# A change to a kernel

A Trainium2 kernel in Tile for eight cores. Each change is traced through the code before it is run; then its result is given, and at the end why.

## The inputs

From the reference program:

~~~python
kernel_name = 'mk_vit_tower_cls_d1_tok_img768_r4_d9675c'
~~~

The reference program's inputs, by name, type and shape, before any split over the cores:

~~~text
x: bfloat16 [128, 3, 64, 64]
cls_tok: bfloat16 [1, 1, 192]
L0_tok_proj_weight: bfloat16 [192, 3, 32, 32]
L0_tok_proj_bias: bfloat16 [192]
L0_tok_pinv: bfloat16 [256, 1024]
L0_attn_w_qkv: bfloat16 [192, 576]
L0_attn_b_qkv: bfloat16 [576]
L0_attn_w_out: bfloat16 [192, 192]
L0_attn_b_out: bfloat16 [192]
L0_ffn_in_weight: bfloat16 [768, 192]
L0_ffn_in_bias: bfloat16 [768]
L0_ffn_out_weight: bfloat16 [768, 192]
~~~

## The kernel

This version passes the check below. Lines that stand in the diff are not repeated here, as marked.

~~~python
import numpy as np
import ml_dtypes
from concourse import bass, mybir
from concourse.libnrt import (
    PhysicalAddress,
    get_dma_mask_from_physical,
    logical_to_physical_core_id,
)
F32 = mybir.dt.float32
BF = mybir.dt.bfloat16
ACTF = mybir.ActivationFunctionType
ALU = mybir.AluOpType
AX = mybir.AxisListType
ENG = mybir.EngineType
def input_shard_spec():
    return {
        "x": (("core_a", "core_b", "hbm"), None, None, None),
# ... lines 18 to 24 stand in the diff
        for par in range(2):
            q = 32 * j + 16 * par
# ... lines 27 to 35 stand in the diff
    out = outs[0]
    x = ins["x"]
    proj, pinv = ins["L0_tok_proj_weight"], ins["L0_tok_pinv"]
    V, S, P_, T = nc.vector, nc.scalar, nc.gpsimd, nc.tensor
    tab = nc.inline_tensor(_tables(), name="ktab")
# ... lines 41 to 49 stand in the diff
        def mmb():
            return pm.tile([128, 1024], BF, name="mm")
        wall = cp.tile([128, 8, 3, 48], BF, name="wall")
        wmine = cp.tile([128, 3, 48], BF, name="wmine")
        fin = [cp.tile([128 if t < 2 else 16, 192], BF, name=f"fin{t}") for t in range(3)]
        allt = [tc.dram_tile([8, 8, 16, 192], BF, name=f"all{t}") for t in range(2)]
        allc = tc.dram_tile([8, 16, 192], BF, name="allc")
        with (
            tc.collective(
                replica_groups=[list(range(8))],
                shared_outs=[wall[:], allt[0][:], allt[1][:], allc[:]],
                sems=3,
            ) as cc,
            tc.manual_schedule(engines=None),
        ):
            s_w, s_0, s_1 = cc.sems
            S.preload_act_table_set("natural_log_exp_and_others")
            pinv_sb = cp.tile([128, 1024], BF, name="pinv_sb")
            proj_sb = cp.tile([72, 2, 1024], BF, name="proj_sb")
            for hh in range(2):
                cs = slice(512 * hh, 512 * hh + 512)
                nc.sync.dma_start(out=pinv_sb[:, cs], in_=pinv[:, cs])
                nc.sync.dma_start(
                    out=proj_sb[:, :, cs],
                    in_=proj[:, :, :, :].rearrange("e c h w -> (e c) (h w)").rearrange("(k p) o -> p k o", k=2)[:, :, cs],
# ... lines 75 to 139 stand in the diff
            def pinv_t(hh):
                pt = mmb()
                for o in range(4):
                    T.transpose(pt[:, 128 * o : 128 * o + 128], pinv_sb[:, 512 * hh + 128 * o : 512 * hh + 128 * o + 128], ident[:])
                V.tensor_copy(out=pinvT[:, 4 * hh : 4 * hh + 4, :], in_=pt[:, 0:512].rearrange("p (o n) -> p o n", o=4))
            def proj_t(o0, n, copy):
                pt = mmb()
                for o in range(n):
                    for k in range(2):
                        T.transpose(
                            pt[:, 144 * o + 72 * k : 144 * o + 72 * k + 72],
                            proj_sb[:, k, 128 * (o0 + o) : 128 * (o0 + o) + 128],
# ... lines 152 to 167 stand in the diff
                base = arm.logical - me
                near, far = [], []
                for r in range(8):
                    ph = logical_to_physical_core_id(base + r, 0, trn_type="TRN2")
                    pa = PhysicalAddress.from_phys(ph)
                    m = get_dma_mask_from_physical(arm.pa.phys, ph)
                    d = bass.Dst(wall[:, me], rid=pa.rid, pnc=pa.pnc, write_sem=s_w.sem)
                    (near if m == 0xFFFF else far).append((m, d))
                fm = far[0][0]
                cc.remote_dma_fused(
                    [
                        bass.RemoteDMATransfer(dma_engine_mask=fm, srcs=[wmine[:]], dsts=[d for _, d in far]),
# ... lines 180 to 202 stand in the diff
                mv = wp.tile([128, 2], F32, name="mv")
                V.bn_aggr(out=mv[0:n], in_=st[0:n])
                return mv
            def ln_rstd(mv, n):
                lt = wp.tile([128, 1], F32, name="lt")
                S.activation(lt[0:n], mv[0:n, 1:2], ACTF.Ln, bias=eps[0:n])
# ... lines 209 to 214 stand in the diff
                    out=z[0:n], in0=src, scalar1=mv[0:n, 0:1], scalar2=rs[0:n, 0:1],
                    op0=ALU.subtract, op1=ALU.mult,
                )
                return z
            def z_transpose(z, n):
                pt = mmb()
                for k in range(2):
                    T.transpose(pt[0:96, n * k : n * k + n], z[0:n, 96 * k : 96 * k + 96], ident[0:n, 0:n])
# ... lines 223 to 319 stand in the diff
                    V.tensor_reduce(out=mx[:, j, :], in_=scj, axis=AX.X, op=ALU.max)
                    T.matmul(
                        scj, lhsT=negid[:], rhs=mx[:, j, :].unsqueeze(2).to_broadcast([128, 8, 17]),
                        start=False, stop=True, skip_group_check=True,
                    )
                    scr = sc[j][:, 0:136].rearrange("p (g r t) -> p g r t", g=4, r=2)
                    S.activation(
                        pr[t][:, :, 32 * j : 32 * j + 32].rearrange("p g (r t) -> p g r t", r=2),
                        scr[:, :, :, t : 16 + t], ACTF.Exp, scale=0.25,
                    )
                    S.activation(pr[t][:, :, 96 + 2 * j : 98 + 2 * j], scr[:, :, :, 16 * (1 - t)], ACTF.Exp, scale=0.25)
            def context(t):
                pt = mmb()
# ... lines 333 to 339 stand in the diff
                S.activation(ls[:], sm[0:96, 0:272], ACTF.Ln)
                rc = wp.tile([96, 272], F32, name="rc")
                S.activation(rc[:], ls[:], ACTF.Exp, scale=-1.0)
                cx = mmt()
                for h in range(2):
                    T.matmul(
                        cx[0:96, 136 * h : 136 * h + 136],
                        lhsT=vcls[:, 96 * h : 96 * h + 96],
                        rhs=pT[:, 8 * h : 8 * h + 8, :].rearrange("p b s -> p (b s)"),
                        start=h == 0, stop=False, skip_group_check=True,
                    )
                for b8 in range(8):
                    for h in range(2):
                        for j in range(3):
                            T.matmul(
                                cx[32 * j : 32 * j + 32, 136 * h + 17 * b8 : 136 * h + 17 * b8 + 17],
                                lhsT=v2[32 * j : 32 * j + 32, 8 * t + b8, h, :],
                                rhs=pT[32 * j : 32 * j + 32, 8 * h + b8, :],
                                start=False, stop=(b8 == 7 and h == 1), tile_position=(32 * j, 32 * j),
                                skip_group_check=True,
                            )
                V.tensor_tensor(
                    out=ctxT[0:96, :, 136 * t : 136 * t + 136].rearrange("p h (s b) -> p h b s", b=8),
                    in0=cx[0:96, 0:272].rearrange("p (h b s) -> p h b s", h=2, b=8),
# ... lines 364 to 392 stand in the diff
                    hp = mmt()
                    for i in range(3):
                        hc = 3 * g + i
                        for k in range(2):
                            T.matmul(
                                hp[:, n * i : n * i + n],
                                lhsT=w1T[kk(k), k, hc : hc + 763 : 6], rhs=z2T[kk(k), k, o : o + n],
                                start=k == 0, stop=k == 1,
                            )
                    S.activation(
                        gT[:, 3 * g : 3 * g + 3, o : o + n], hp[:, 0 : 3 * n].rearrange("p (i n) -> p i n", i=3), ACTF.Gelu
# ... lines 404 to 413 stand in the diff
                dst = allc[me] if t == 2 else allt[t][me].rearrange("b s e -> s b e")
                ph = logical_to_physical_core_id(base, 0, trn_type="TRN2")
                pa = PhysicalAddress.from_phys(ph)
                cc.remote_dma_fused(
                    [
                        bass.RemoteDMATransfer(
                            dma_engine_mask=get_dma_mask_from_physical(arm.pa.phys, ph),
                            srcs=[fin[t][:]],
                            dsts=[bass.Dst(dst, rid=pa.rid, pnc=pa.pnc, write_sem=sem.sem)],
                        )
                    ]
                )
            TOT = 16 * 4 + 8 * 4
# ... lines 427 to 458 stand in the diff
            norm2(0, mv0, rs0)
            mv1 = outproj(1)
            rs1 = rstd_pool(mv1, 128)
            hidden(0, 128)
            mv2 = outproj(2)
            rs2 = rstd_pool(mv2, 16)
# ... lines 465 to 475 stand in the diff
            for arm in tc.SwitchCoreId([ENG.Pool, ENG.SP, ENG.Activation], n=128):
                send(arm, 1, s_1)
                send(arm, 2, s_1)
                if arm.logical % 8 == 0:
                    cc.wait_inc(s_1, 2 * TOT, acquire=[allt[1][:], allc[:]])
                    store(1, nc.sync, 0, 4)
                    store(1, nc.scalar, 4, 8)
                    nc.sync.dma_start(out=out[:, 0, :].rearrange("(r b) e -> b r e", r=8), in_=allc[:].rearrange("r b e -> b r e"))
~~~

## The check

Each version is built for the chip and then run in the instruction-level simulator with its race detector on. The run must end, and the outputs must be finite and agree with the reference within bounds. A version can fail by a data race, a semaphore race, a deadlock, NaN or inf, wrong values, a read of memory that it has not written, or a refusal by the build. The simulator fills memory that was never written with NaN and refuses most reads of bytes that still belong to an earlier tile. Tile gives a tile its slot at its first write; tiles of one tag take their slots in the order in which the code first writes them, while other ready work may be reordered; a deadlock over slots is found when the kernel is built. The race detector takes semaphore waits and drains, with what follows from them, as order. Queue order serves between TensorE's matmuls and transposes, except in the row-tile case below; on another engine it does not order a compute instruction's write after an earlier compute instruction's read, whatever the distance. It also counts as data races, when nothing orders them, two engines on one PSUM bank and 32-partition quadrant, reads included; two matmuls from different row tiles of one tiling mode into one bank and quadrant; and two Pool instructions in which different Q7 cores both read or both write the same 16 partitions, the cores being counted from each operand's start partition. A wait on an engine's compute instruction covers its earlier compute instructions. Most reads of SBUF or PSUM bytes last written under another tensor's name are refused, padding included.

## Change 1, to the kernel above

~~~diff
--- before.py
+++ after.py
@@ -18,7 +18,7 @@
         "L0_tok_proj_weight": (("core_a", "core_b"), None, None, None),
         "L0_tok_pinv": ("hbm", None),
     }
-TW = 96 + 192 + 2
+TW = 96 + 192 + 384
 def _tables():
     t = np.zeros((128, TW), np.float32)
     for j in range(3):
@@ -27,9 +27,9 @@
             t[q : q + 16, q : q + 16] = 1
             t[96 + 2 * j + par, q : q + 16] = 1
             for h in range(2):
-                c = 96 + 96 * h + q
-                t[96 + 2 * j + par, c : c + 16] = 1
-            t[q : q + 16, 288 + par] = 1
+                c = 96 * h + q
+                t[96 + 2 * j + par, 96 + c : 96 + c + 16] = 1
+                t[:, 288 + 192 * par + c : 288 + 192 * par + c + 16] = 1
     return t.astype(ml_dtypes.bfloat16)
 def kernel(tc, ins, outs):
     nc = tc.nc
@@ -41,9 +41,8 @@
     with (
         tc.sbuf_pool(name="c", bufs=1) as cp,
         tc.sbuf_pool(name="w", bufs=2) as wp,
-        tc.psum_pool(name="pb", bufs=3) as pb,
-        tc.psum_pool(name="ph", bufs=1) as ph_,
-        tc.psum_pool(name="pm", bufs=4) as pm,
+        tc.psum_pool(name="pt", bufs=1) as pt_,
+        tc.psum_pool(name="pm", bufs=5) as pm,
     ):
         def mmt():
             return pm.tile([128, 512], F32, name="mm")
@@ -75,65 +74,79 @@
                 )
             x_sb = cp.tile([128, 3, 512], BF, name="x_sb")
             for ph in range(2):
-                for t in range(2):
-                    nc.sync.dma_start(
-                        out=x_sb[64 * ph + 32 * t : 64 * ph + 32 * t + 32],
-                        in_=x[8 * t : 8 * t + 8, :, :, :]
-                        .rearrange("b c (i g p) w -> g i b c (p w)", i=4, g=2)[ph],
-                    )
+                nc.sync.dma_start(
+                    out=x_sb[64 * ph : 64 * ph + 64],
+                    in_=x[:, :, :, :].rearrange("b c (i g p) w -> g i b c (p w)", i=4, g=2)[ph],
+                )
+            w1_sb = cp.tile([128, 6, 192], BF, name="w1_sb")
+            nc.sync.dma_start(out=w1_sb[:], in_=ins["L0_ffn_in_weight"][:, :].rearrange("(p k) n -> p k n", k=6))
             wqkv = cp.tile([97, 2, 576], BF, name="wqkv")
             nc.sync.dma_start(out=wqkv[0:96], in_=ins["L0_attn_w_qkv"][:, :].rearrange("(k p) n -> p k n", p=96))
-            w1_sb = cp.tile([128, 6, 192], BF, name="w1_sb")
-            nc.sync.dma_start(out=w1_sb[:], in_=ins["L0_ffn_in_weight"][:, :].rearrange("(p k) n -> p k n", k=6))
             wo = cp.tile([97, 2, 192], BF, name="wo")
-            nc.sync.dma_start(out=wo[0:96], in_=ins["L0_attn_w_out"][:, :].rearrange("(k p) n -> p k n", p=96))
             w2 = cp.tile([128, 6, 192], BF, name="w2")
-            nc.sync.dma_start(out=w2[:], in_=ins["L0_ffn_out_weight"][:, :].rearrange("(p k) n -> p k n", k=6))
             w1T = cp.tile([97, 2, 768], BF, name="w1T")
-            warm = cp.tile([128, 512], BF, name="warm")
+            warm = cp.tile([128, 256], BF, name="warm")
             V.memset(warm[:], 0.0)
-            ones = cp.tile([128, 128], BF, name="ones")
-            V.memset(ones[:], 1.0)
             ident = cp.tile([128, 128], BF, name="ident")
             P_.memset(ident[:], 0.0)
             P_.affine_select(
                 out=ident[:], in_=ident[:], compare_op=ALU.not_equal, fill=1.0, base=0,
                 pattern=[[-1, 128]], channel_multiplier=1,
             )
-            cls16 = cp.tile([16, 192], BF, name="cls16")
-            P_.dma_start(out=cls16[:], in_=ins["cls_tok"][0, :, :].to_broadcast([16, 192]))
+            cls = cp.tile([128, 192], BF, name="cls")
+            V.memset(cls[:], 0.0)
+            P_.dma_start(out=cls[0:16, :], in_=ins["cls_tok"][0, :, :].to_broadcast([16, 192]))
             rpb = cp.tile([128, 192], BF, name="rpb")
             V.memset(rpb[:], 0.0)
             P_.dma_start(out=rpb[0:1, :], in_=ins["L0_tok_proj_bias"][:].unsqueeze(0))
             P_.dma_start(out=wqkv[96:97, 1, :], in_=ins["L0_attn_b_qkv"][:].unsqueeze(0))
             ktab = cp.tile([128, TW], BF, name="ktab_sb")
             P_.dma_start(out=ktab[:], in_=tab[:, :])
+            P_.dma_start(out=w1T[96:97, 1, :], in_=ins["L0_ffn_in_bias"][:].unsqueeze(0))
             P_.dma_start(out=wo[96:97, 1, :], in_=ins["L0_attn_b_out"][:].unsqueeze(0))
-            P_.dma_start(out=w1T[96:97, 1, :], in_=ins["L0_ffn_in_bias"][:].unsqueeze(0))
             onesx = ktab[:, 0:96]
             maskv = ktab[96:128, 96:288]
+            mk = ktab[0:97, 288:672].rearrange("p (r n) -> p r n", r=2)
+            nhalf = cp.tile([128, 1], F32, name="nhalf")
+            V.memset(nhalf[:], -0.5)
             eps = cp.tile([128, 1], F32, name="eps")
             V.memset(eps[:], 1e-5)
-            zT = cp.tile([97, 2, 528], BF, name="zT")
+            ones = cp.tile([128, 128], BF, name="ones")
+            V.memset(ones[:], 1.0)
+            zT = cp.tile([97, 2, 640], BF, name="zT")
+            zTc = cp.tile([97, 2, 16], BF, name="zTc")
             ctxT = cp.tile([97, 2, 272], BF, name="ctxT")
             z2T = cp.tile([97, 2, 272], BF, name="z2T")
-            V.memset(zT[96:97, 1, :], 1.0)
+            zgaps = zT[:].rearrange("p k (g n) -> p k g n", n=128)[:, :, 0:5:2]
+            for k in range(2):
+                V.memset(zgaps[:, k], 0.0)
+            V.memset(zT[96:97, 1, 128:256], 1.0)
+            V.memset(zT[96:97, 1, 384:512], 1.0)
+            V.memset(zTc[96:97, 1, :], 1.0)
             V.memset(ctxT[96:97, 1, :], 1.0)
             V.memset(z2T[96:97, 1, :], 1.0)
-            qT = cp.tile([96, 2, 2, 32, 8], BF, name="qT")
+            qT = cp.tile([96, 2, 512], BF, name="qT")
+            kT = cp.tile([96, 2, 2, 34, 8], BF, name="kT")
+            v2 = cp.tile([96, 16, 2, 32], BF, name="v2")
             pr = [cp.tile([128, 4, 128], BF, name=f"pr{t}") for t in range(2)]
             vcls = cp.tile([128, 192], BF, name="vcls")
-            P_.memset(qT[:, :, :, 17:32, :], 0.0)
+            P_.memset(qT[:, :, 0:120], 0.0)
+            P_.memset(qT[:, :, 392:512], 0.0)
             for t in range(2):
                 P_.memset(pr[t][:, :, 96:128], 0.0)
             P_.memset(vcls[0:96, :], 0.0)
             negid = cp.tile([128, 128], BF, name="negid")
-            P_.tensor_scalar(out=negid[:], in0=ident[:], scalar1=-1.0, scalar2=None, op0=ALU.mult)
-            mask = cp.tile([128, 2], F32, name="mask")
-            wt = ph_.tile([128, 512], F32, name="wt")
+            P_.memset(negid[:], 0.0)
+            P_.affine_select(
+                out=negid[:], in_=negid[:], compare_op=ALU.not_equal, fill=-1.0, base=0,
+                pattern=[[-1, 128]], channel_multiplier=1,
+            )
+            wt = pt_.tile([128, 512], F32, name="wt")
+            tp = [pt_.tile([128, 512], F32, name=f"tp{t}") for t in range(2)]
+            res = [tp[0][:, 0:192], tp[1][:, 0:192], tp[1][0:16, 192:384]]
             def heat(n):
                 for i in range(n):
-                    T.matmul(wt[:, 0:256], lhsT=warm[:, 0:128], rhs=warm[:, 0:256], start=True, stop=True)
+                    T.matmul(wt[:, 0:256], lhsT=warm[:, 0:128], rhs=warm[:], start=True, stop=True)
             heat(10)
             pinvT = cp.tile([128, 8, 128], BF, name="pinvT")
             projT = cp.tile([128, 8, 144], BF, name="projT")
@@ -152,16 +165,22 @@
                             ident[0:72, 0:72],
                         )
                 copy(out=projT[:, o0 : o0 + n, :], in_=pt[:, 0 : 144 * n].rearrange("p (o n) -> p o n", o=n))
-            def fold(o0, n):
-                for o in range(o0, o0 + n):
-                    T.matmul(wps[:, 0:144], lhsT=pinvT[:, o, :], rhs=projT[:, o, :], start=o == 0, stop=o == 7)
             pinv_t(0)
             proj_t(0, 4, S.copy)
             pinv_t(1)
             proj_t(4, 2, V.tensor_copy)
             proj_t(6, 2, S.copy)
+            xo = cp.tile([128, 3, 4, 128], BF, name="xo")
+            def x_order(c, copy):
+                copy(
+                    out=xo[:, c].rearrange("p j (r q) -> p j r q", r=8),
+                    in_=x_sb[:, c, :].rearrange("p (r j q) -> p j r q", r=8, j=4),
+                )
+            x_order(0, V.tensor_copy)
+            x_order(2, S.copy)
             wps = mmt()
-            fold(0, 8)
+            for o in range(8):
+                T.matmul(wps[:, 0:144], lhsT=pinvT[:, o, :], rhs=projT[:, o, :], start=o == 0, stop=o == 7)
             V.tensor_copy(out=wmine[:], in_=wps[:, 0:144].rearrange("p (e c) -> p c e", c=3))
             for arm in tc.SwitchCoreId([ENG.Pool], n=128):
                 me = arm.logical % 8
@@ -180,23 +199,21 @@
                         bass.RemoteDMATransfer(dma_engine_mask=0xFFFF & ~fm, srcs=[wmine[:]], dsts=[d for _, d in near]),
                     ]
                 )
-            xT = cp.tile([128, 3, 512], BF, name="xT")
-            xo = cp.tile([128, 3, 4, 128], BF, name="xo")
-            for c in range(3):
-                xoc = xo[:, c].rearrange("p j (r q) -> p j r q", r=8)
-                xic = x_sb[:, c, :].rearrange("p (r j q) -> p j r q", r=8, j=4)
-                V.tensor_copy(out=xoc, in_=xic)
-            heat(6)
-            for c in range(3):
+            V.memset(wo[0:1, 0, 0:1], 0.0)
+            V.memset(w2[0:1, 0, 0:1], 0.0)
+            nc.sync.dma_start(out=wo[0:96], in_=ins["L0_attn_w_out"][:, :].rearrange("(k p) n -> p k n", p=96))
+            nc.sync.dma_start(out=w2[:], in_=ins["L0_ffn_out_weight"][:, :].rearrange("(p k) n -> p k n", k=6))
+            xT = cp.tile([128, 3, 2, 256], BF, name="xT")
+            x_order(1, V.tensor_copy)
+            heat(4)
+            for c in (0, 2, 1):
                 pt = mmb()
                 for j in range(4):
                     T.transpose(pt[:, 128 * j : 128 * j + 128], xo[:, c, j, :], ident[:])
-                src = pt[:, 0:512].rearrange("p (j g b) -> p j g b", j=4, b=8)
-                dst = xT[:, c, :].rearrange("p (g j b) -> p j g b", j=4, b=8)
-                if c == 1:
-                    V.tensor_copy(out=dst, in_=src)
-                else:
-                    S.copy(out=dst, in_=src)
+                src = pt[:, 0:512].rearrange("p (j g t b) -> p t j g b", j=4, t=2, b=8)
+                for t in range(2):
+                    dst = xT[:, c, t, :].rearrange("p (g j b) -> p j g b", j=4, b=8)
+                    (S.copy if c == 2 else V.tensor_copy)(out=dst, in_=src[:, t])
             def ln_stats(src, n):
                 st = wp.tile([128, 6], F32, name="st")
                 V.bn_stats(out=st[0:n], in_=src)
@@ -209,6 +226,12 @@
                 rs = wp.tile([128, 1], F32, name="rs")
                 S.activation(rs[0:n], lt[0:n], ACTF.Exp, scale=-0.5)
                 return rs
+            def rstd_pool(mv, n):
+                rs = wp.tile([128, 1], F32, name="rs")
+                ve = wp.tile([128, 1], F32, name="lt")
+                V.tensor_scalar(out=ve[0:n], in0=mv[0:n, 1:2], scalar1=1e-5, scalar2=None, op0=ALU.add)
+                P_.tensor_tensor(out=rs[0:n], in0=ve[0:n], in1=nhalf[0:n], op=ALU.pow)
+                return rs
             def ln_apply(src, mv, rs, n):
                 z = wp.tile([128, 192], BF, name="z")
                 V.tensor_scalar(
@@ -223,97 +246,114 @@
                 return pt[0:96, 0 : 2 * n].rearrange("p (k n) -> p k n", k=2)
             def kk(k):
                 return slice(0, 97) if k else slice(0, 96)
-            mv = ln_stats(cls16[:], 16)
+            mv = ln_stats(cls[0:16], 16)
             rs = ln_rstd(mv, 16)
-            zc = ln_apply(cls16[:], mv, rs, 16)
-            V.tensor_copy(out=mask[:], in_=ktab[:, 288:290])
-            def cls_vals():
-                V.tensor_copy(out=zT[0:96, :, 256:272], in_=z_transpose(zc, 16))
+            zc = ln_apply(cls[0:16], mv, rs, 16)
+            wkm = cp.tile([97, 2, 2, 192], BF, name="wkm")
+            for k in range(2):
+                P_.tensor_tensor(
+                    out=wkm[kk(k), k], in0=wqkv[kk(k), k, 192:384].unsqueeze(1).to_broadcast([97 if k else 96, 2, 192]),
+                    in1=mk[kk(k)], op=ALU.mult,
+                )
+            def w1_transpose(k, copy):
+                pt = mmb()
+                for h in range(6):
+                    T.transpose(pt[0:96, 128 * h : 128 * h + 128], w1_sb[:, h, 96 * k : 96 * k + 96], ident[:])
+                copy(
+                    out=w1T[0:96, k, :].rearrange("p (n h) -> p h n", h=6),
+                    in_=pt[0:96, 0:768].rearrange("p (h n) -> p h n", h=6),
+                )
+            w1_transpose(0, S.copy)
+            heat(3)
+            cc.wait_inc(s_w, 64, acquire=[wall[:]])
+            def tokens(t):
+                T.matmul(res[t], lhsT=ones[:], rhs=rpb[:], start=True, stop=False, skip_group_check=True)
+                for ck in range(6):
+                    c, ph = ck // 2, ck % 2
+                    T.matmul(
+                        res[t].rearrange("p (a e) -> p a e", a=4),
+                        lhsT=xT[:, c, t, 128 * ph : 128 * ph + 128],
+                        rhs=wall[:].rearrange("p (a h) c e -> p a h c e", h=2)[:, :, ph, c, :],
+                        start=False, stop=ck == 5, skip_group_check=True,
+                    )
+            def cls_rows():
+                T.matmul(res[2], lhsT=ident[:, 0:16], rhs=cls[:], start=False, stop=True, skip_group_check=True)
+                V.tensor_copy(out=zTc[0:96], in_=z_transpose(zc, 16))
+                cp_ = mmt()
+                for g in range(6):
+                    for k in range(2):
+                        w = wqkv[kk(k), k, 96 * g : 96 * g + 96] if g < 2 else wkm[kk(k), k, g % 2, 96 * (g // 2 - 1) : 96 * (g // 2)]
+                        T.matmul(cp_[0:96, 16 * g : 16 * g + 16], lhsT=w, rhs=zTc[kk(k), k, :], start=k == 0, stop=k == 1)
                 vcp = mmt()
                 for k in range(2):
                     T.matmul(
                         vcp[96:128, 0:192],
-                        lhsT=zT[kk(k), k, 256:257].to_broadcast([97 if k else 96, 32]),
+                        lhsT=zTc[kk(k), k, 0:1].to_broadcast([97 if k else 96, 32]),
                         rhs=wqkv[kk(k), k, 384:576],
                         start=k == 0, stop=k == 1, tile_position=(0, 96),
                     )
+                V.tensor_copy(out=qT[:, :, 248:264], in_=cp_[0:96, 0:32].rearrange("p (h n) -> p h n", h=2))
+                V.tensor_copy(
+                    out=kT[:, :, :, 16:18, :].rearrange("p h r s b -> p (h r) (s b)"),
+                    in_=cp_[0:96, 32:96].rearrange("p (g n) -> p g n", g=4),
+                )
                 V.tensor_tensor(out=vcls[96:128, :], in0=vcp[96:128, 0:192], in1=maskv, op=ALU.mult)
-            def w1_transpose(k):
-                pt = mmb()
-                for h in range(6):
-                    T.transpose(pt[0:96, 128 * h : 128 * h + 128], w1_sb[:, h, 96 * k : 96 * k + 96], ident[:])
-                S.copy(
-                    out=w1T[0:96, k, :].rearrange("p (n h) -> p h n", h=6),
-                    in_=pt[0:96, 0:768].rearrange("p (h n) -> p h n", h=6),
-                )
-            cc.wait_inc(s_w, 64, acquire=[wall[:]])
-            h1 = [cp.tile([128, 192], F32, name=f"h1_{t}") for t in range(2)]
-            kT = cp.tile([96, 2, 2, 2, 17, 8], BF, name="kT")
-            v2 = cp.tile([96, 16, 2, 32], BF, name="v2")
-            def tokens(t):
-                tp = mmt()
-                T.matmul(tp[:, 0:192], lhsT=ones[:, 0:128], rhs=rpb[:], start=True, stop=False)
-                for ck in range(6):
-                    c, ph = ck // 2, ck % 2
-                    T.matmul(
-                        tp[:, 0:192].rearrange("p (a e) -> p a e", a=4),
-                        lhsT=xT[:, c, 256 * ph + 128 * t : 256 * ph + 128 * t + 128],
-                        rhs=wall[:].rearrange("p (a h) c e -> p a h c e", h=2)[:, :, ph, c, :],
-                        start=False, stop=ck == 5,
-                    )
-                return tp
             def z_store(t, z):
-                ztv = z_transpose(z, 128)
-                V.tensor_copy(out=zT[0:96, :, 128 + 144 * t : 256 + 144 * t], in_=ztv)
-                S.copy(out=zT[0:96, :, 400 * t : 400 * t + 128], in_=ztv)
+                V.tensor_copy(out=zT[0:96, :, 128 + 256 * t : 256 + 256 * t], in_=z_transpose(z, 128))
             def qk(t):
-                rhs = lambda k: zT[kk(k), k, 128 + 136 * t : 264 + 136 * t]
-                def proj_to(p, o, c0):
+                sl = slice(18, 34) if t else slice(0, 16)
+                def to(p, o, w):
                     for k in range(2):
-                        T.matmul(p[0:96, o : o + 136], lhsT=wqkv[kk(k), k, c0 : c0 + 96], rhs=rhs(k), start=k == 0, stop=k == 1)
-                qp, k0, k1 = mmt(), mmt(), mmt()
+                        T.matmul(
+                            p[0:96, o : o + 128], lhsT=w(k), rhs=zT[kk(k), k, 128 + 256 * t : 256 + 256 * t],
+                            start=k == 0, stop=k == 1,
+                        )
+                kps = []
                 for h in range(2):
-                    proj_to(qp, 136 * h, 96 * h)
-                proj_to(k0, 0, 192)
-                proj_to(k1, 0, 288)
-                S.copy(out=qT[:, :, t, 0:17, :], in_=qp[0:96, 0:272].rearrange("p (h s b) -> p h s b", h=2, b=8))
-                for h, kp in ((0, k0), (1, k1)):
+                    kp = mmt()
                     for par in range(2):
-                        dst, src = kT[:, h, t, par, :, :], kp[0:96, 0:136].rearrange("p (s b) -> p s b", b=8)
-                        if h:
-                            S.mul(out=dst, in_=src, mul=mask[0:96, par : par + 1])
-                        else:
-                            V.tensor_scalar(out=dst, in0=src, scalar1=mask[0:96, par : par + 1], scalar2=None, op0=ALU.mult)
+                        to(kp, 128 * par, lambda k: wkm[kk(k), k, par, 96 * h : 96 * h + 96])
+                    kps.append(kp)
+                qp = mmt()
+                for h in range(2):
+                    to(qp, 128 * h, lambda k: wqkv[kk(k), k, 96 * h : 96 * h + 96])
+                for h in range(2):
+                    (S.copy if h else V.tensor_copy)(
+                        out=kT[:, h, :, sl, :], in_=kps[h][0:96, 0:256].rearrange("p (r s b) -> p r s b", r=2, b=8)
+                    )
+                S.copy(out=qT[:, :, 120 + 144 * t : 248 + 144 * t], in_=qp[0:96, 0:256].rearrange("p (h n) -> p h n", h=2))
             def vals(t):
                 vp = mmt()
+                wv = lambda k, j, par: wqkv[kk(k), k, 384:576].rearrange("p (h j r d) -> p j r h d", h=2, j=3, r=2)[:, j, par]
+                ov = vp[:].rearrange("p (b h r d) -> p b r h d", b=8, h=2, r=2)
                 for b8 in range(8):
-                    for k in range(2):
-                        for j in range(3):
-                            T.matmul(
-                                vp[32 * j : 32 * j + 32, 64 * b8 : 64 * b8 + 64].rearrange("p (h n) -> p h n", h=2),
-                                lhsT=zT[kk(k), k, 272 * t + b8 : 272 * t + 249 + b8 : 8],
-                                rhs=wqkv[kk(k), k, 384:576].rearrange("p (h n) -> p h n", h=2)[:, :, 32 * j : 32 * j + 32],
-                                start=k == 0, stop=k == 1,
-                                tile_position=(0, 32 * j),
-                            )
-                for par in range(2):
-                    src = vp[0:96, :].rearrange("p (b h r d) -> p r (b h) d", b=8, h=2, r=2)[:, par]
-                    dst = v2[:, 8 * t : 8 * t + 8, :, 16 * par : 16 * par + 16].rearrange("p b h d -> p (b h) d")
-                    S.mul(out=dst, in_=src, mul=mask[0:96, par : par + 1])
-            def softmax(t):
-                sc = [pb.tile([128, 512], F32, name="sc") for j in range(3)]
+                    for par in range(2):
+                        o = 256 * t + (0 if par else 128) + b8
+                        for k in range(2):
+                            for j in range(3):
+                                T.matmul(
+                                    ov[32 * j : 32 * j + 32, b8, par],
+                                    lhsT=zT[kk(k), k, o : o + 249 : 8], rhs=wv(k, j, par),
+                                    start=k == 0, stop=k == 1, tile_position=(0, 32 * j),
+                                )
+                S.copy(out=v2[:, 8 * t : 8 * t + 8, :, :].rearrange("p b h n -> p (b h n)"), in_=vp[0:96, :])
+            def scores(t):
+                sc = [mmt() for j in range(3)]
                 for g in range(4):
                     h, s = g // 2, g % 2
                     for c in range(4):
+                        o = 256 * t + 4 * s + c
                         for j in range(3):
                             T.matmul(
                                 sc[j][32 * c : 32 * c + 32, 34 * g : 34 * g + 34].rearrange("p (r t) -> p r t", r=2),
-                                lhsT=qT[32 * j : 32 * j + 32, h, t, :, 4 * s + c],
-                                rhs=kT[32 * j : 32 * j + 32, h, t, :, :, 4 * s + c],
+                                lhsT=qT[32 * j : 32 * j + 32, h, o : o + 249 : 8],
+                                rhs=kT[32 * j : 32 * j + 32, h, :, 17 * t : 17 * t + 17, 4 * s + c],
                                 start=g == 0, stop=False,
                                 tile_position=(32 * j, 32 * c),
                                 skip_group_check=True,
                             )
+                return sc
+            def softmax(t, sc):
                 mx = wp.tile([128, 3, 8], BF, name="mx")
                 for j in range(3):
                     scj = sc[j][:, 0:136].rearrange("p (g t) -> p g t", t=17)
@@ -333,7 +373,7 @@
                 for g in range(4):
                     T.transpose(pt[:, 128 * g : 128 * g + 128], pr[t][:, g, :], ident[:])
                 pT = wp.tile([128, 16, 17], BF, name="pT")
-                V.tensor_copy(out=pT[:], in_=pt[:, 0:512].rearrange("p (b r) -> p b r", r=32)[:, :, 0:17])
+                V.tensor_copy(out=pT[:], in_=pt[:, 0:512].rearrange("p (b r) -> p b r", r=32)[:, :, 15 - 15 * t : 32 - 15 * t])
                 sm = mmt()
                 T.matmul(sm[0:96, 0:272], lhsT=onesx, rhs=pT[:].rearrange("p b s -> p (b s)"), start=True, stop=True)
                 ls = wp.tile([96, 272], F32, name="ls")
@@ -364,29 +404,18 @@
                     in1=rc[:].rearrange("p (h b s) -> p h b s", h=2, b=8),
                     op=ALU.mult,
                 )
-            h2 = [cp.tile([128, 192], F32, name=f"h2_{t}") for t in range(3)]
             def nn(t):
                 return 128 if t < 2 else 16
             def outproj(t):
                 n = nn(t)
-                ap = mmt()
                 o = (0, 144, 128)[t]
                 for k in range(2):
-                    T.matmul(ap[0:n, 0:192], lhsT=ctxT[kk(k), k, o : o + n], rhs=wo[kk(k), k, :], start=k == 0, stop=k == 1)
-                V.tensor_tensor(out=h2[t][0:n], in0=ap[0:n, 0:192], in1=(h1[t][:] if t < 2 else cls16[:]), op=ALU.add)
-                return ln_stats(h2[t][0:n], n)
+                    T.matmul(res[t], lhsT=ctxT[kk(k), k, o : o + n], rhs=wo[kk(k), k, :], start=False, stop=k == 1, skip_group_check=True)
+                return ln_stats(res[t], n)
             def norm2(t, mv, rs):
                 n = nn(t)
-                z = ln_apply(h2[t][0:n], mv, rs, n)
+                z = ln_apply(res[t], mv, rs, n)
                 V.tensor_copy(out=z2T[0:96, :, 128 * t : 128 * t + n], in_=z_transpose(z, n))
-            nhalf = cp.tile([128, 1], F32, name="nhalf")
-            P_.memset(nhalf[:], -0.5)
-            def rstd_pool(mv, n):
-                ve = wp.tile([128, 1], F32, name="lt")
-                V.tensor_scalar(out=ve[0:n], in0=mv[0:n, 1:2], scalar1=1e-5, scalar2=None, op0=ALU.add)
-                rs = wp.tile([128, 1], F32, name="rs")
-                P_.tensor_tensor(out=rs[0:n], in0=ve[0:n], in1=nhalf[0:n], op=ALU.pow)
-                return rs
             gT = cp.tile([128, 6, 272], BF, name="gT")
             def hidden(o, n):
                 for g in range(2):
@@ -404,10 +433,9 @@
                     )
             def final(t):
                 n = nn(t)
-                fp = mmt()
                 for hc in range(6):
-                    T.matmul(fp[0:n, 0:192], lhsT=gT[:, hc, 128 * t : 128 * t + n], rhs=w2[:, hc, :], start=hc == 0, stop=hc == 5)
-                V.tensor_tensor(out=fin[t][0:n], in0=fp[0:n, 0:192], in1=h2[t][0:n], op=ALU.add)
+                    T.matmul(res[t], lhsT=gT[:, hc, 128 * t : 128 * t + n], rhs=w2[:, hc, :], start=False, stop=hc == 5, skip_group_check=True)
+                V.tensor_copy(out=fin[t][0:n], in_=res[t])
             def send(arm, t, sem):
                 me = arm.logical % 8
                 base = arm.logical - me
@@ -427,32 +455,32 @@
             outv = out[:, 1:17, :].rearrange("(r t b) s e -> t r b (s e)", r=8, t=2)
             def store(t, eng, r0, r1):
                 eng.dma_start(out=outv[t, r0:r1], in_=allt[t][r0:r1].rearrange("r b s e -> r b (s e)"))
-            tps = [tokens(0), tokens(1)]
-            cls_vals()
-            heat(6)
+            tokens(0)
+            tokens(1)
             mvs, rss = [None, None], [None, None]
-            mvs[0] = ln_stats(tps[0][:, 0:192], 128)
+            mvs[0] = ln_stats(res[0], 128)
             rss[0] = ln_rstd(mvs[0], 128)
-            mvs[1] = ln_stats(tps[1][:, 0:192], 128)
-            z0 = ln_apply(tps[0][:, 0:192], mvs[0], rss[0], 128)
+            cls_rows()
+            heat(4)
+            mvs[1] = ln_stats(res[1], 128)
+            z0 = ln_apply(res[0], mvs[0], rss[0], 128)
             rss[1] = ln_rstd(mvs[1], 128)
-            S.copy(out=h1[0][:], in_=tps[0][:, 0:192])
             z_store(0, z0)
             heat(2)
-            z1 = ln_apply(tps[1][:, 0:192], mvs[1], rss[1], 128)
+            z1 = ln_apply(res[1], mvs[1], rss[1], 128)
             qk(0)
-            S.copy(out=h1[1][:], in_=tps[1][:, 0:192])
             z_store(1, z1)
             vals(0)
-            softmax(0)
+            sc0 = scores(0)
             qk(1)
+            softmax(0, sc0)
             vals(1)
             context(0)
-            softmax(1)
-            w1_transpose(0)
+            sc1 = scores(1)
+            softmax(1, sc1)
             mv0 = outproj(0)
             rs0 = ln_rstd(mv0, 128)
-            w1_transpose(1)
+            w1_transpose(1, S.copy)
             heat(4)
             context(1)
             S.preload_act_table_set("gelu_and_others")
@@ -465,11 +493,12 @@
             norm2(1, mv1, rs1)
             norm2(2, mv2, rs2)
             final(0)
-            for arm in tc.SwitchCoreId([ENG.Pool, ENG.SP], n=128):
+            for arm in tc.SwitchCoreId([ENG.Pool, ENG.SP, ENG.Activation], n=128):
                 send(arm, 0, s_0)
                 if arm.logical % 8 == 0:
                     cc.wait_inc(s_0, TOT, acquire=[allt[0][:]])
-                    store(0, nc.sync, 0, 8)
+                    store(0, nc.sync, 0, 4)
+                    store(0, nc.sync, 4, 8)
             hidden(128, 144)
             final(1)
             final(2)
~~~

### Trace

**Step 1. Hunks in order.**
- `TW` becomes 96+192+384 = 672. `_tables` drops the `par` column and adds two 192-wide masks.
- PSUM: `pb`/`ph` go. `pt` (bufs=1) holds `wt`, `tp0`, `tp1`; `pm` gets 5.
- Loads: one `x` DMA per `ph`; `cls` [128,192] replaces `cls16`; `mk`, `nhalf`, `zTc`, `zgaps`; new shapes for `zT`, `qT`, `kT`; `negid` by `affine_select`; `res` views.
- `fold` inlined; `x_order` split.
- `memset` ahead of the `wo`/`w2` DMAs; `xT` gains a `t` axis.
- `rstd_pool` moved; `wkm` built on Pool; `tokens`, `cls_rows`, `z_store`, `qk`, `vals`, `scores`/`softmax` rewritten.
- `context` slice `15 - 15*t`; `outproj`, `norm2`, `final` work in `res`.
- Order of calls; a third engine in the first `SwitchCoreId`; `store(0)` split.

**Step 2. PSUM space.** `pt` takes 3 one-bank tags and `pm` 5 slots of 2 KiB (512 fp32 or 1024 bf16). Total 8, the limit on the Trainium skill's PSUM page. It fits exactly.

**Step 3. Does the x regrouping keep token order?** The DMA fills partition 64·ph+16·i+b, b in 0..15, with 4·16 = 64 rows. After the transpose the column is 128j+partition, read as `(j g t b)` with t=2, b=8, so g = 4ph+i. The destination is `xT[:, c, t, 32g+8j+b]`. `lhsT` takes `128*ph : 128*ph+128`, which is 32i+8j+b. For i=3, j=3, b=7 that gives 127. Row 8·(4i+j)+b matches the token-major layout. All three `c` of `xo` are written (0, 2, then 1) before their transposes.

**Step 4. Accumulating in `res`.** `tokens(t)` opens with `start=True` on bank `tp[t]`, M=128, clearing the bits of the whole bank in four quadrants. `res[2]` is `tp[1][0:16, 192:384]`, and its first matmul has `start=False`. Could it add to stale data? `tokens(1)` precedes it and cleared those columns; it set only 0:192. So the identity matmul overwrites, then sets columns 192:384 in quadrant 0. `outproj(2)` and `final(2)` add onto that. No later matmul on `tp0` or `tp1` uses `start=True`; `heat` writes `wt`. The bits therefore survive to `final`.
Could the cls matmul be moved ahead of the clear? Both are TensorE writes to one bank of one tensor, which Tile keeps in queue order. Their K is 128, 96 or 97, so no separate 32-row tiles appear.
VectorE reads `res[1]` while PE adds to `res[2]`: same tensor and bank, so Tile serialises the pair. The rows of `cls` beyond 16 come from `V.memset(cls[:], 0.0)`, so K=128 reads no unwritten bytes.

**Step 5. `vals` and the zero gaps.** `zT` has five groups of 128; `0:5:2` zeroes 0, 2, 4, and groups 1, 3 get z at 128+256t. For t=0, par 0: o=128+b8, sixteen token columns then sixteen zeros. Par 1: o=b8, zeros then tokens. For t=1, par 0, b8=7: o=391, last index 391+248 = 639, in bounds. Row 96 of k=1 is zero in gaps and 1 in token groups, so the bias follows the mask. This reproduces nonzero rows 32j+16par, which `pr[t]` uses as `(r t)`. `wv` picks column 96h+32j+16par+d; `ov` lands at 64b+32h+16r+d, agreeing with `v2`. Groups on different j lie in different quadrants, and the two k of each follow one another before the next `start`.

**Step 6. `qT`, `kT` and the reversed halves.** `qT`: zeros 0:120, tokens 120:248, cls 248:264, tokens 264:392, zeros 392:512; all 512 columns are written. For t=0 the 32 rows are 15 zero, 16 token, 1 cls; `15:32` selects tokens then cls. For t=1 they are cls, 16 tokens, 15 zeros; `0:17` selects cls then tokens. `ctxT` thus has tokens 0:128, cls 128:144, tokens 144:272, as `o = (0, 144, 128)[t]` expects.
`kT` slots: t=0 reads 0:17 (cls at 16); t=1 reads 17:34 (cls at 17, tokens 18:34). `softmax` takes tokens at `t : 16+t` and cls at `16*(1-t)`, consistent. Zero query rows give exp(0), finite.

**Step 7. `wkm` and `cls_rows`.** `mk` column 192par+96h+32j+16par is 1 on all rows, including 96, so the bias is masked too. Pool reads and writes SBUF only, each operand from partition 0, so core assignments agree. For g=2..5 the weights are (h0,r0), (h0,r1), (h1,r0), (h1,r1), the order of `(h r)`. Six `start` pulses on `cp_` come one complete group after another; bits alone are cleared, so earlier sums stay. `zTc` row 96 of k=1 is memset before use. `vcp` and `maskv` both start at partition 96.

**Step 8. Do five `mm` slots deadlock?** At `scores(0)` three `sc` are live until `softmax(0)`, which is coded after `qk(1)`. `qk(1)` needs `kp0`, `kp1`, `qp`: six in all. The first two take the remaining slots once `vp` and the older `qk(0)` tiles are read; those readers come earlier on ScalarE and VectorE. `qp` must wait for `kp0` or `kp1`. The reader of `kp0`, `V.tensor_copy` into `kT`, is coded after the `qp` matmuls but sits on another engine and needs only `kp0`. Slots come from a free pool, so it can run first and free one. A strict rotation would instead want `sc[0]`, whose `negid` matmul follows `qp` on PE: a cycle. The free pool avoids it. Elsewhere: `cls_rows` holds three, `context` three, `scores(1)` three after readers that need nothing later.

**Step 9. Row tiles on reused banks.** `sc[j]` uses row tile 32j alone in its bank. A slot passes on only after its readers finish, and these follow every matmul into it. No PE write from another row tile overlaps.

**Step 10. `wp` tags.** `z`: `zc` is consumed by `cls_rows` before `z1` needs its slot. `mv` and `rs`: the cls pair is done at `zc`, leaving two live. With `mv1`, `mv2` after `norm2(0)`, again two.

**Step 11. Semaphores and loads.** `s_w` waits 64 and `s_0` waits `TOT` = 96 as before; no increment was altered. The added Activation engine in the first switch issues nothing there, and each core sends before core 0 waits, so no circle forms. The `memset` of `wo[0:1, 0, 0:1]` is a tracked write-after-write before the DMA, which covers that byte range again. `warm[:]` is 256 wide, as `heat` uses. `nhalf` is written before `rstd_pool`.

**Step 12. Forecast.** No fault was found. The riskiest new access is `res[2]` with `start=False` in the bank of `res[1]`; `tokens(1)` with `start=True` ahead of `cls_rows()` closes it. The remaining doubt is slot pressure at `qk(1)`, which rests on slots coming from the free pool. A pass is expected.

Verdict before the run: it passes the check (chance of passing: 80 in 100).

### Result

The version passed the check.

## Why change 1 passed

A near version read memory that it had not written, or went out of bounds:

~~~text
concourse.bass_interp.WorkerFailure: Worker process crashed during simulation: 1 (exit code 1), 2 (exit code 1), 3 (exit code 1), 4 (exit code 1), 5 (exit code 1), 6 (exit code 1), 7 (exit code 1), 8 (exit code 1)
Worker 1 raised RuntimeError: Attempt to read data for sbuf tensor qT_173 (id: 31) accessed memory that's partially uninitialized
(The other workers' errors are in this exception's `raised`, and on stderr.)
~~~

From that version to this one:

~~~diff
--- before.py
+++ after.py
@@ -126,10 +126,11 @@
             V.memset(ctxT[96:97, 1, :], 1.0)
             V.memset(z2T[96:97, 1, :], 1.0)
-            qT = cp.tile([96, 2, 392], BF, name="qT")
+            qT = cp.tile([96, 2, 512], BF, name="qT")
             kT = cp.tile([96, 2, 2, 34, 8], BF, name="kT")
             v2 = cp.tile([96, 16, 2, 32], BF, name="v2")
             pr = [cp.tile([128, 4, 128], BF, name=f"pr{t}") for t in range(2)]
             vcls = cp.tile([128, 192], BF, name="vcls")
-            P_.memset(qT[:, :, 272:392], 0.0)
+            P_.memset(qT[:, :, 0:120], 0.0)
+            P_.memset(qT[:, :, 392:512], 0.0)
             for t in range(2):
                 P_.memset(pr[t][:, :, 96:128], 0.0)
@@ -292,5 +293,5 @@
                         start=k == 0, stop=k == 1, tile_position=(0, 96),
                     )
-                V.tensor_copy(out=qT[:, :, 128:144], in_=cp_[0:96, 0:32].rearrange("p (h n) -> p h n", h=2))
+                V.tensor_copy(out=qT[:, :, 248:264], in_=cp_[0:96, 0:32].rearrange("p (h n) -> p h n", h=2))
                 V.tensor_copy(
                     out=kT[:, :, :, 16:18, :].rearrange("p h r s b -> p (h r) (s b)"),
@@ -321,5 +322,5 @@
                         out=kT[:, h, :, sl, :], in_=kps[h][0:96, 0:256].rearrange("p (r s b) -> p r s b", r=2, b=8)
                     )
-                S.copy(out=qT[:, :, 8 * sl.start : 8 * sl.stop], in_=qp[0:96, 0:256].rearrange("p (h n) -> p h n", h=2))
+                S.copy(out=qT[:, :, 120 + 144 * t : 248 + 144 * t], in_=qp[0:96, 0:256].rearrange("p (h n) -> p h n", h=2))
             def vals(t):
                 vp = mmt()
@@ -342,5 +343,5 @@
                     h, s = g // 2, g % 2
                     for c in range(4):
-                        o = 136 * t + 4 * s + c
+                        o = 256 * t + 4 * s + c
                         for j in range(3):
                             T.matmul(
@@ -373,5 +374,5 @@
                     T.transpose(pt[:, 128 * g : 128 * g + 128], pr[t][:, g, :], ident[:])
                 pT = wp.tile([128, 16, 17], BF, name="pT")
-                V.tensor_copy(out=pT[:], in_=pt[:, 0:512].rearrange("p (b r) -> p b r", r=32)[:, :, 0:17])
+                V.tensor_copy(out=pT[:], in_=pt[:, 0:512].rearrange("p (b r) -> p b r", r=32)[:, :, 15 - 15 * t : 32 - 15 * t])
                 sm = mmt()
                 T.matmul(sm[0:96, 0:272], lhsT=onesx, rhs=pT[:].rearrange("p b s -> p (b s)"), start=True, stop=True)
~~~

The tight spot is the query operand of `scores(t)`. `qT[32 * j : 32 * j + 32, h, o : o + 249 : 8]` takes 32 columns, and `scores(0)` is coded before `qk(1)`.

The passing layout is zeros 0:120, t=0 tokens 120:248, class 248:264, t=1 tokens 264:392, zeros 392:512. With `o = 256 * t + 4 * s + c`, t=0 stays within 0:256 and t=1 within 256:512. So `scores(0)` needs only the memsets, `qk(0)` and `cls_rows`. Its 15 zero, 16 token and 1 class rows are picked by `15 - 15 * t : 32 - 15 * t`; t=1 has class, tokens, zeros and picks 0:17.

In the near version t=0 tokens lay at 0:128, class at 128:144, t=1 tokens at 144:272 and zeros at 272:392. Its t=0 read also reached 255, so 144:256 had no writer until `qk(1)`. That fits "partially uninitialized" on `qT_173`; the message names no instruction, but only `scores` reads `qT`, and `scores(1)` comes after `qk(1)` and reads 136:392, all written by then, so the reader is `scores(0)`.

The deciding rule, that the never-written bytes of a matmul operand may as a rule not be read, comes from the stated check and the message. The rows read in excess were discarded by `0:17`, so harm on a chip is unclear and not run.

The trace in hindsight. Right place: step 6's row list for t=0 (15 zero, 16 token, 1 cls) and the matching slices settle it. Its "all 512 columns are written" alone does not, since all 392 columns of the near version were written too, 144:272 only by `qk(1)`; step 6 did not check that order. Step 11 is false in "in the first switch", and step 1 in "a third engine in the first `SwitchCoreId`": the first `SwitchCoreId` is the `wmine` broadcast on `[ENG.Pool]`; Activation joins the second, which holds `send(arm, 0, s_0)`. Step 9 is false in "row tile 32j alone in its bank": the K=128 `negid` matmul also writes `scj`; it reads `mx`, so it follows VectorE's max over the finished scores. Step 8's doubt about slots at `qk(1)` is settled, since the build found no deadlock; its cycle under strict rotation was not run. Step 12 ranked `res[2]` riskiest; the near version broke at `qT`.

To carry over. When a padded operand is packed so that neighbouring groups share columns, list every column each group's strided slice reads and check that its writer comes before that group's first read in code order, including rows later discarded.
